# A change to a kernel

A Trainium2 kernel in raw Bass. Each change is traced through the code before it is run; then its result is given, and at the end why.

## The inputs

From the reference program:

~~~python
kernel_name = 'mk_early_fusion_embed_d2_tok_img1024_r4_2883b9'
~~~

The reference program's inputs, by name, type and shape:

~~~text
x: float32 [32, 96, 96, 3]
x_txt: int32 [32, 32]
L0_tok_W_proj: float32 [256, 768]
L0_tok_b_proj: float32 [256]
L0_tok_pos_emb: float32 [36, 256]
L0_txt_weights: float32 [1026, 256]
L0_attn_ln_gamma: float32 [256]
L0_attn_ln_beta: float32 [256]
L0_attn_Wq: float32 [32, 32]
L0_attn_bq: float32 [32]
L0_attn_Wk: float32 [32, 32]
L0_attn_bk: float32 [32]
L0_attn_Wv: float32 [32, 32]
L0_attn_bv: float32 [32]
L0_attn_Wp: float32 [32, 32]
L0_attn_u_bias: float32 [8, 32]
L0_attn_v_bias: float32 [8, 32]
L0_attn_Wo: float32 [256, 256]
L0_attn_bo: float32 [256]
L0_ffn_w1: float32 [1024, 256]
L0_ffn_conv_w: float32 [1024, 1, 3]
L0_ffn_conv_b: float32 [1024]
L0_ffn_w2: float32 [256, 1024]
L1_attn_qkv_w: float32 [48, 256]
L1_attn_qkv_b: float32 [48]
L1_attn_proj_w: float32 [256, 256]
L1_attn_proj_b: float32 [256]
L1_ffn_Wr: float32 [8, 256]
L1_ffn_br: float32 [8]
L1_ffn_W1: float32 [8, 1024, 256]
L1_ffn_b1: float32 [8, 1024]
L1_ffn_W2: float32 [8, 256, 1024]
L1_ffn_b2: float32 [8, 256]
~~~

## The kernel

This version passes the check below. Parts that the changes do not touch are left out, as marked.

~~~python
import numpy as np
import concourse.bass as bass
from concourse import mybir
from contextlib import ExitStack
F32 = mybir.dt.float32
BF16 = mybir.dt.bfloat16
I32 = mybir.dt.int32
U32 = mybir.dt.uint32
ALU = mybir.AluOpType
ACT = mybir.ActivationFunctionType
AX = mybir.AxisListType
RED = bass.bass_isa.ReduceOp
P = 128
B, S_IMG, S_TXT = 32, 36, 32
S = S_IMG + S_TXT
NTOK = B * S
D = 256
C = D // P
TILES = NTOK // P
# ... lines 20 to 41 left out
E = 8
MAX_TILES = (NTOK + E * (P - 1)) // P
DOWN_AFTER = 4
EPS = 1e-5
MAGIC = 1.5 * 2.0 ** 23
# ... lines 47 to 65 left out
def program(nc, a, out):
    ctx = ExitStack()
    with ctx:
        def sb(name, shape, dt=F32):
            return ctx.enter_context(nc.sbuf_tensor(name, shape, dt))
# ... lines 71 to 73 left out
        hT_t = sb("hT", [P, C * NTOK])
        yT_t = sb("yT", [P, C * NTOK])
# ... lines 76 to 130 left out
        r = Region(yT_t, 0, C * NTOK)
        tok_i = r.take([NTXT], I32, TAB)
# ... lines 133 to 152 left out
        qstep = sb("qstep", [P, TILES])
        qinv = sb("qinv", [P, TILES])
        r = Region(tm_t, 0, TILES * D)
        kbd = [r.take([C, HC * S]) for _ in range(DEEP)]
        qu = [r.take([C, S]) for _ in range(DEEP)]
        yst = [r.take([C, S]) for _ in range(DEEP)]
        qv = r.take([C, S])
        ctxn = r.take([H, DH], parts=S)
        ctxT = r.take([C, S])
        r = last_experts()
        pbd = r.take([C, HC * SP1])
        posp = [r.take([C, HC * SP1], parts=S) for _ in range(2)]
        poss = [r.take([C, HC * S], parts=S) for _ in range(2)]
        sx = [r.take([H, S], parts=S) for _ in range(2)]
        pr = [r.take([H, S], parts=S) for _ in range(2)]
        prT = r.take([H, S], parts=S)
        vaug = [r.take([H, DH + 1], parts=S) for _ in range(2)]
        rz = r.take([H], parts=S)
        mx = [r.take([H], parts=S) for _ in range(2)]
        r = Region(moe_w, DIAG_SLOT * WE, (DIAG_SLOT + 1) * WE)
        pe_bd = r.take([C, HC * SP1])
        wp_bd = r.take([P])
        r = last_experts()
        sv = [r.take([FJ, GN]) for _ in range(2)]
        si = r.take([FJ, GN], BF16)
        uu = [r.take([GB, S + 2]) for _ in range(len(UP_BANKS))]
        tt = {j: r.take([GB, S]) for j in range(FJ) if j not in PE_CHUNKS}
        am = [r.take([GN]) for _ in range(2)]
        r = Region(moe_w, DIAG_SLOT * WE, (DIAG_SLOT + 1) * WE)
        diag = r.take([len(PE_CHUNKS), 3, P])
        mr = [r.take([GN]) for _ in range(2)]
        mi = [r.take([GN]) for _ in range(2)]
        fo = [r.take([C, GN]) for _ in range(2)]
        ziT = yT_t[:, 0:NTOK].bitcast(BF16).rearrange("p (c n) -> p c n", c=C)
        rsb = yT_t[:, NTOK:2 * NTOK]
        wqkv = sb("wqkv", [P, C * 3 * HS])
        wqkv_v = wqkv[:, :].rearrange("p (c n) -> p c n", c=C)
        bq1 = sb("bq1", [HS, 1])
        bk1 = sb("bk1", [HS, 1])
        bv1 = sb("bv1", [S, HS])
        pj = sb("pj", [HS, D])
        pjb = sb("pjb", [P, C])
        cmask = sb("cmask", [S, S])
        pj_raw = carve_pj = Region(moe_w, RAW_SLOT * WE, (RAW_SLOT + 1) * WE).take([D, NREP], parts=HS)
        r = Region(tm_t, 0, TILES * D)
        y7 = [r.take([C, GN]) for _ in range(2)]
        q7 = [r.take([GN], parts=HS) for _ in range(2)]
        k7 = [r.take([GN], parts=HS) for _ in range(2)]
        v7 = [r.take([GB, HS], parts=S) for _ in range(2)]
        w7 = [r.take([GB, S], parts=S) for _ in range(2)]
        o7 = [r.take([GN], parts=HS) for _ in range(2)]
        wr = sb("wr", [P, C * E])
        br = sb("br", [P, E])
        lg = sb("lg", [P, TILES * E])
        lgv = lg[:, :].rearrange("p (t e) -> p t e", e=E)
        z3 = hT_t[:, :].rearrange("p (t d) -> p t d", t=TILES)
        r = Region(yT_t, 0, C * NTOK)
        zTs = [r.take([C, 2 * P]) for _ in range(2)]
        oh = r.take([TILES, E])
        ohb = r.take([TILES, E], BF16)
        rt = r.take([TILES, E])
        rcol = r.take([TILES])
        rev = r.take([E])
        thr = r.take([E, TILES])
        cmp_ = r.take([E, TILES])
        cntp = r.take([E])
        cntb = r.take([E], BF16)
        nt = r.take([E])
        tend = r.take([E])
        tst = r.take([E])
        it24 = r.take([MAX_TILES, E])
        te = r.take([MAX_TILES])
        triu = r.take([P], BF16)
# ... lines 226 to 231 stand in the diff
        r = Region(yT_t, 0, C * NTOK)
        xt = [r.take([D]) for _ in range(2)]
        xT = [r.take([D]) for _ in range(2)]
        h1 = r.take([FF])
        hTm = r.take([FJ, P])
        ysb = [r.take([D]) for _ in range(2)]
        b1s = [r.take([FJ]) for _ in range(2)]
        GATH = 6
        fg = z3
        ps = ctx.enter_context(nc.psum_tensor("ps", [P, 8, PSUM_W], F32))
        scr = [nc.dram_tensor(f"shift{i}", [H, S * SP1], F32, kind="Internal").ap() for i in range(2)]
        xs = nc.dram_tensor("sorted_rows", [MAX_TILES * P, D], F32, kind="Internal").ap()
        ys = nc.dram_tensor("sorted_out", [MAX_TILES * P, D], F32, kind="Internal").ap()
        (pool_past, sync_past, ld_emb, ld_txt, ld_ln, ld_at, ld_w12, ld_ff, ld_a1, ld_pj, ld_rt, ld_b2, ld_pe, ld_moe, ld_moe5, ld_moe467,
         consts, iotas, txt_step, posb_ok, emb_mm, emb_out, txt_mm, txt_out,
         ln_staged, ln_tokps, ln_tok, ln_bn, ln_ba, ln_mv, ln_ve, ln_rstd, ln_z, ln_zT, ln_out,
         q_z, q_amax, q_step, q_inv, q_mul, q_diag, q_bps,
         wq_abs, wq_sum, wq_mean, wq_inv, wq_a, wq_b, wq_done, pj_done) = [sem(n) for n in (
             "pool_past sync_past ld_emb ld_txt ld_ln ld_at ld_w12 ld_ff ld_a1 ld_pj ld_rt ld_b2 ld_pe ld_moe ld_moe5 ld_moe467 "
             "consts iotas txt_step posb_ok emb_mm emb_out txt_mm txt_out "
             "ln_staged ln_tokps ln_tok ln_bn ln_ba ln_mv ln_ve ln_rstd ln_z ln_zT ln_out "
             "q_z q_amax q_step q_inv q_mul q_diag q_bps "
             "wq_abs wq_sum wq_mean wq_inv wq_a wq_b wq_done pj_done").split()]
        (at_bias, at_pbps, at_pbd, at_y, at_qkps, at_qkv, at_vps, at_v, at_posps, at_posp, at_cps, at_s, at_mx,
         at_sub, at_p, at_pTps, at_pT, at_ctxps, at_rz, at_ctx, at_ctxTps, at_ctxT, at_wops, at_res, at_ones) = [
             sem(n) for n in (
                 "at_bias at_pbps at_pbd at_y at_qkps at_qkv at_vps at_v at_posps at_posp at_cps at_s at_mx "
                 "at_sub at_p at_pTps at_pT at_ctxps at_rz at_ctx at_ctxTps at_ctxT at_wops at_res at_ones").split()]
        (ff_pad, ff_diag, ff_cv, ff_mm, ff_u, ff_t1, ff_t2, ff_t3, ff_s, ff_am, ff_red, ff_mr, ff_mi, ff_mul, ff_si, ff_ops,
         ff_fo, ff_fo_free, ff_res) = [sem(n) for n in (
             "ff_pad ff_diag ff_cv ff_mm ff_u ff_t1 ff_t2 ff_t3 ff_s ff_am ff_red ff_mr ff_mi ff_mul ff_si ff_ops "
             "ff_fo ff_fo_free ff_res").split()]
        (a1_y, a1_qps, a1_kps, a1_q, a1_k, a1_vps, a1_v, a1_wps, a1_w, a1_ops, a1_o, a1_pps, a1_res) = [
            sem(n) for n in (
                "a1_y a1_qps a1_kps a1_q a1_k a1_vps a1_v a1_wps a1_w a1_ops a1_o a1_pps a1_res").split()]
        (z_kept, rt_c, rt_lgps, rt_lg, rt_step, rt_cntps, rt_pos, rt_te, rt_pps, rt_cb, sc_zero, sc_rows,
         mo_b1, mo_xTps, mo_xT, mo_h1ps, mo_h1a, mo_h1b, mo_hTps, mo_hTa, mo_hTb, mo_yps, mo_y,
         fin_add, fin_out, st_zero) = [
            sem(n) for n in (
                "z_kept rt_c rt_lgps rt_lg rt_step rt_cntps rt_pos rt_te rt_pps rt_cb sc_zero sc_rows "
                "mo_b1 mo_xTps mo_xT mo_h1ps mo_h1a mo_h1b mo_hTps mo_hTa mo_hTb mo_yps mo_y "
                "fin_add fin_out st_zero").split()]
        ld_patch = [sem(f"ld_patch{i}") for i in range(EG)]
        at_out = [sem(f"at_out{i}") for i in range(2)]
        at_in = [sem(f"at_in{i}") for i in range(2)]
        mo_xin = [sem(f"mo_xin{i}") for i in range(2)]
        mo_yout = [sem(f"mo_yout{i}") for i in range(2)]
        fin_in = [sem(f"fin_in{i}") for i in range(GATH)]
        block = ctx.enter_context(nc.Block())
        def tokps(par):
            return ps[:, par, :]
        def zTps(par):
            return ps[:, 2 + par, :]
        def pairs_then_last(e, step, last):
            step(0, 0, 2)
            step(1, 1, 2)
            with e.Fori(1, PAIRS // 2) as i:
                step(2 * i, 0, 2)
                step(2 * i + 1, 1, 2)
            last(PAIRS, 0, 1)
        def on_pe(g, j):
            return g * len(PE_CHUNKS) + sum(c <= j for c in PE_CHUNKS)
        def on_dve(g, j):
            return g * (FJ - len(PE_CHUNKS)) + sum(c <= j for c in range(FJ) if c not in PE_CHUNKS)
        def batches(e, part, order):
            def step(i, q):
                for name, lag in order:
                    b, turn = DEEP * i + q - lag, (DEEP // 2) * i + (q - lag) // 2
                    if not isinstance(b, int) or 0 <= b < B:
                        part[name](b, (q - lag) % DEEP, turn)
            for s in range(2 * DEEP):
                step(s // DEEP, s % DEEP)
            with e.Fori(2, B // DEEP) as i:
                for q in range(DEEP):
                    step(i, q)
            for s in range(B, B + LAG):
                step(s // DEEP, s % DEEP)
        @block.sync
        def _(sp):
            sp.dma_start(wproj, a["w_proj"]).then_inc(ld_emb, 16)
            for g in range(EG):
                sp.dma_start(patches[:, g], a["patches"][:, g]).then_inc(ld_patch[g], 16)
                if g == 0:
                    sp.dma_start(posb, a["pos"]).then_inc(ld_emb, 16)
                    sp.dma_start(bproj[:, :], a["b_proj"]).then_inc(ld_emb, 16)
            sp.dma_start(w1raw, a["w1"]).then_inc(ld_w12, 16)
            sp.dma_start(w2raw, a["w2"]).then_inc(ld_w12, 16)
            for t, n in ((gamma, "gamma"), (beta, "beta")):
                sp.dma_start(t[:, :], a[n]).then_inc(ld_ln, 16)
            for t, n in ((bqu, "u_bias"), (bqv, "v_bias"), (wsum[:, 0:1], "bq"), (bk0, "bk"), (bv0, "bv"),
                         (bo0, "bo"), (wq_bd, "wq"), (wk_bd, "wk"), (wv_bd, "wv"), (wo, "wo")):
                sp.dma_start(t[:, :], a[n]).then_inc(ld_at, 16)
            for t, n in ((convw, "conv_w"), (convb, "conv_b")):
                sp.dma_start(t[:, :], a[n]).then_inc(ld_ff, 16)
            for t, n in ((wqkv, "wqkv"), (bq1, "bq1"), (bk1, "bk1"), (bv1, "bv1"), (pjb, "pjb")):
                sp.dma_start(t[:, :], a[n]).then_inc(ld_a1, 16)
            for t, n in ((wr, "wr"), (br, "br"), (b1, "b1")):
                sp.dma_start(t[:, :], a[n]).then_inc(ld_rt, 16)
            for e in range(W_EARLY):
                sp.dma_start(moe_w[:, e * WE:(e + 1) * WE], a["moe_w"][:, e]).then_inc(ld_moe, 16)
            def scores_back(b, q, turn):
                par = q % 2
                wait(sp, at_s, b - 1)
                sp.sem_inc(sync_past, 1)
                sp.wait_ge(at_out[par], 16 * turn + 16)
                sp.dma_start(poss[par].rearrange("p a (h c) -> p (a h) c", c=S),
                             scr[par][:, S:S + S * S].rearrange("h (i c) -> i h c", c=S)).then_inc(at_in[par], 16)
            def scores_out(b, q, turn):
                par = q % 2
                wait(sp, at_in[par], 16 * turn)
                sp.sem_inc(sync_past, 1)
                sp.wait_ge(at_posp, b + 1)
                sp.dma_start(scr[par].rearrange("h (i c) -> i h c", c=SP1),
                             posp[par].rearrange("p a (h c) -> p (a h) c", c=SP1)).then_inc(at_out[par], 16)
            batches(sp, {"back": scores_back, "out": scores_out}, [("back", 2), ("out", 1)])
            sp.wait_ge(st_zero, 1)
            for n in range(3):
                k = MAX_TILES // 3 * P
                sp.dma_start(xs[n * k:(n + 1) * k, :].rearrange("(p t) d -> p (t d)", p=P),
                             zeros).then_inc(sc_zero, 16)
            sp.wait_ge(sc_zero, 48)
            sp.dma_start(pj_raw, a["pj"]).then_inc(ld_pj, 16)
            sp.wait_ge(pj_done, 1)
            sp.dma_start(moe_w[:, RAW_SLOT * WE:(RAW_SLOT + 1) * WE], a["moe_w"][:, RAW_SLOT]).then_inc(ld_moe5, 16)
            sp.wait_ge(ff_res, GROUPS)
            for e in (DIAG_SLOT, *range(RAW_SLOT + 1, E)):
                sp.dma_start(moe_w[:, e * WE:(e + 1) * WE], a["moe_w"][:, e]).then_inc(ld_moe467, 16)
            sp.dma_start(b2[:, :], a["b2"]).then_inc(ld_b2, 16)
            def rows_in(i, par):
                wait(sp, mo_xTps, i - 1)
                sp.dma_start(xt[par], xs[bass.ds(i * P, P), :]).then_inc(mo_xin[par], 16)
            def rows_out(i, par):
                sp.wait_ge(mo_y, i + 1)
                sp.dma_start(ys[bass.ds(i * P, P), :], ysb[par]).then_inc(mo_yout[par], 16)
            sp.wait_ge(sc_rows, 16 * TILES)
            rows_in(0, 0)
            rows_in(1, 1)
            with sp.Fori(0, MAX_TILES // 2 - 1) as i:
                for par in range(2):
                    rows_in(2 * i + 2 + par, par)
                    rows_out(2 * i + par, par)
            rows_out(MAX_TILES - 2, 0)
            rows_out(MAX_TILES - 1, 1)
            for t in range(TILES):
                sp.wait_ge(fin_add, t + 1)
                sp.dma_start(out[t * P:(t + 1) * P, :], tm[:, t]).then_inc(fin_out, 16)
            sp.wait_ge(fin_out, 16 * TILES)
        @block.gpsimd
        def _(gp):
            gp.iota(gidx, [[1, NTXT]], base=0, channel_multiplier=0,
                    allow_small_or_imprecise_dtypes=True).then_inc(iotas, 1)
            gp.iota(base.rearrange("p (b s) -> p b s", b=B), [[S_TXT, B], [0, S_TXT]], base=0,
                    channel_multiplier=0, allow_small_or_imprecise_dtypes=True).then_inc(iotas, 1)
            gp.iota(pid[:, :], [[0, 1]], base=0, channel_multiplier=1,
                    allow_small_or_imprecise_dtypes=True).then_inc(iotas, 1)
            gp.memset(ident[:, :], 0.0).then_inc(consts, 1)
            gp.memset(onesf[:, :], 1.0).then_inc(consts, 1)
            gp.memset(neg_half[:, :], -0.5).then_inc(consts, 1)
            gp.memset(hmask[:, :], 1.0).then_inc(consts, 1)
            gp.memset(cmask[:, :], 1.0).then_inc(consts, 1)
            gp.wait_ge(consts, 5)
            gp.affine_select(out=ident[:, :], in_=ident[:, :], compare_op=ALU.not_equal, fill=1.0,
                             base=0, pattern=[[-1, P]], channel_multiplier=1).then_inc(consts, 1)
            gp.affine_select(out=cmask[:, :], in_=cmask[:, :], compare_op=ALU.is_ge, fill=0.0,
                             base=0, pattern=[[1, S]], channel_multiplier=-1).then_inc(consts, 1)
            gp.affine_select(out=hmask[:, :], in_=hmask[:, :], compare_op=ALU.is_ge, fill=0.0,
                             base=0, pattern=[[-DH, HC]], channel_multiplier=1).then_inc(consts, 1)
            gp.wait_ge(consts, 8)
            gp.affine_select(out=hmask[:, :], in_=hmask[:, :], compare_op=ALU.is_ge, fill=0.0,
                             base=DH - 1, pattern=[[DH, HC]], channel_multiplier=-1).then_inc(consts, 1)
            gp.tensor_copy(identb[:, :], ident[:, :]).then_inc(consts, 1)
            def past(gp):
                gp.sem_inc(pool_past, 1)
            def ln_rstd_all(k):
                for part, (lo, hi) in enumerate(PARTS):
                    n = 2 * k + part + 1
                    gp.wait_ge(ln_mv, n)
                    if k == 0:
                        gp.tensor_scalar(ve[:, lo:hi], var[:, lo:hi], 1.0 + EPS, EPS * EPS,
                                         ALU.mult, ALU.add).then_inc(ln_ve, 1)
                    else:
                        gp.tensor_scalar(ve[:, lo:hi], var[:, lo:hi], EPS, None, ALU.add).then_inc(ln_ve, 1)
                    gp.wait_ge(ln_ve, n)
                    gp.tensor_tensor(rstd[:, lo:hi], ve[:, lo:hi], neg_half[:, lo:hi], ALU.pow).then_inc(ln_rstd, 1)
            ln_rstd_all(0)
            for par in range(2):
                gp.memset(vaug[par][:, :, DH:DH + 1], 1.0).then_inc(at_ones, 1)
            def y_slice(b, q, turn):
                wait(gp, at_vps, b - 3)
                gp.tensor_copy(yst[q], yT[:, :, bass.ds(b * S, S)]).then_inc(at_y, 1)
            def weight_sums(b, q, turn):
                if isinstance(b, int) and b == 2:
                    for n in range(2):
                        gp.wait_ge(wq_abs, n + 1)
                        gp.partition_all_reduce(wsum[:, 2 + n:3 + n], w1m[:, n:n + 1], P,
                                                RED.add).then_inc(wq_sum, 1)
            def subtract_max(b, q, turn):
                gp.wait_ge(at_mx, b + 1)
                gp.tensor_tensor(sx[q % 2], sx[q % 2], mx[q % 2].unsqueeze(2).to_broadcast([S, H, S]),
                                 ALU.subtract).then_inc(at_sub, 1)
            gp.wait_ge(ln_out, LN_STEPS)
            batches(gp, {"y": y_slice, "sub": subtract_max, "weights": weight_sums},
                    [("y", 0), ("sub", 3), ("weights", 0)])
            gp.wait_ge(wq_done, 2)
            gp.memset(zeros, 0.0).then_inc(st_zero, 1)
            gp.wait_ge(ld_ff, 32)
            gp.wait_ge(at_pbd, 2)
            for n, j in enumerate(PE_CHUNKS):
                for k in range(3):
                    ins = gp.tensor_scalar(diag[:, n, k], ident[:, :], convw[:, 3 * j + k:3 * j + k + 1], None,
                                           ALU.mult)
            ins.then_inc(ff_diag, 1)
            ln_rstd_all(1)
            def step_diagonal(u, par, n):
                wait(gp, q_bps, u - 1)
                past(gp)
                for m in range(n):
                    ins = gp.tensor_tensor(stage[par][:, m * P:(m + 1) * P], ident[:, :],
                                           qstep[:, bass.ds(2 * u + m, 1)].to_broadcast([P, P]), ALU.mult)
                ins.then_inc(q_diag, 1)
            gp.wait_ge(q_step, 1)
            gp.wait_ge(ln_tokps, 2 * LN_STEPS)
            pairs_then_last(gp, step_diagonal, step_diagonal)
            for u in uu:
                gp.memset(u[:, :, 0:1], 0.0)
                gp.memset(u[:, :, S + 1:S + 2], 0.0).then_inc(ff_pad, 1)
            def quantise(g, par):
                gp.wait_ge(ff_am, g + 1)
                wait(gp, ff_fo, g - 1)
                past(gp)
                gp.partition_all_reduce(mr[par], am[par], P, RED.absmax).then_inc(ff_red, 1)
                gp.wait_ge(ff_red, g + 1)
                past(gp)
                gp.tensor_scalar(mr[par], mr[par], EPS, 1.0 / 127.0, ALU.max, ALU.mult).then_inc(ff_mr, 1)
                if isinstance(g, int) and g == GROUPS - 1:
                    return
                gp.wait_ge(ff_mi, g + 1)
                gp.tensor_tensor(sv[par], sv[par], mi[par].unsqueeze(1).to_broadcast([P, FJ, GN]),
                                 ALU.mult).then_inc(ff_mul, 1)
            def ff_add(g, par):
                gp.wait_ge(ff_fo, g + 1)
                gp.tensor_tensor(hT[:, :, bass.ds(g * GN, GN)], hT[:, :, bass.ds(g * GN, GN)], fo[par],
                                 ALU.add).then_inc(ff_res, 1)
                gp.wait_ge(ff_res, g + 1)
                gp.sem_inc(ff_fo_free, 1)
            gp.sem_inc(ff_fo_free, 2)
            quantise(0, 0)
            def two_groups(i):
                quantise(2 * i + 1, 1)
                ff_add(2 * i, 0)
                quantise(2 * i + 2, 0)
                ff_add(2 * i + 1, 1)
            two_groups(0)
            with gp.Fori(1, GROUPS // 2 - 1) as i:
                two_groups(i)
            quantise(GROUPS - 1, 1)
            ff_add(GROUPS - 2, 0)
            ff_add(GROUPS - 1, 1)
            ln_rstd_all(2)
            ln_rstd_all(3)
            gp.wait_ge(rt_lg, LN_STEPS)
            gp.iota(rev, [[-1, E]], base=E, channel_multiplier=0,
                    allow_small_or_imprecise_dtypes=True).then_inc(rt_c, 1)
            gp.iota(thr, [[0, E], [P, TILES]], base=0, channel_multiplier=0,
                    allow_small_or_imprecise_dtypes=True).then_inc(rt_c, 1)
            gp.iota(it24, [[1, MAX_TILES], [0, E]], base=0, channel_multiplier=0,
                    allow_small_or_imprecise_dtypes=True).then_inc(rt_c, 1)
            gp.memset(onesb, 1.0).then_inc(rt_c, 1)
            gp.wait_ge(rt_c, 4)
            gp.affine_select(out=triu, in_=onesb, compare_op=ALU.is_gt, fill=0.0, base=0,
                             pattern=[[1, P]], channel_multiplier=-1).then_inc(rt_c, 1)
            gp.wait_ge(rt_pos, 1)
            gp.wait_ge(z_kept, LN_STEPS)
            gp.wait_ge(sc_zero, 48)
            for t in range(TILES):
                gp.indirect_dma_start(xs, bass.IndirectOffsetOnAxis(ap=posu[:, t:t + 1], axis=0),
                                      z3[:, t], None).then_inc(sc_rows, 16)
            def bias_slice(i, par):
                e = gp.value_load(tei[0:1, bass.ds(i, 1)], min_val=0, max_val=E - 1)
                wait(gp, mo_hTa, i - 1)
                wait(gp, mo_hTb, i - 1)
                past(gp)
                gp.tensor_copy(b1s[par], b1[:, bass.ds(e * FJ, FJ)]).then_inc(mo_b1, 1)
            gp.wait_ge(rt_te, 1)
            bias_slice(0, 0)
            bias_slice(1, 1)
            with gp.Fori(1, MAX_TILES // 2) as i:
# ... lines 519 to 526 stand in the diff
                                      bass.IndirectOffsetOnAxis(ap=posu[:, t:t + 1], axis=0)
                                      ).then_inc(fin_in[t % GATH], 16)
        @block.scalar
        def _(act):
            act.dma_start(tok_i, a["x_txt"]).then_inc(ld_txt, 16)
            act.dma_start(tab, a["table"]).then_inc(ld_emb, 16)
            act.dma_start(wp_bd, a["wp"]).then_inc(ld_pe, 16)
            act.dma_start(pe_bd, a["pe_bd"]).then_inc(ld_pe, 16)
            for m in range(4):
                c, half = m // 2, m % 2
                act.wait_ge(txt_mm, m + 1)
                dst = hT[:, c].rearrange("p (b s) -> p b s", s=S)[:, half * B // 2:(half + 1) * B // 2, S_IMG:S]
                act.activation(dst, ps[:, 4 + m, 0:PSUM_W].rearrange("p (b s) -> p b s", s=S_TXT),
                               ACT.Copy).then_inc(txt_out, 1)
            for c in range(C):
                act.wait_ge(at_pbps, c + 1)
                act.activation(pbd[:, c], ps[:, 4 + c, 0:HC * SP1], ACT.Copy).then_inc(at_pbd, 1)
            def evac_tok(k):
                def step(u, par, n):
                    g = k * LN_STEPS + u
                    act.wait_ge(ln_tokps, g + 1)
                    act.activation(tm_t[:, bass.ds(u * 2 * D, n * D)], tokps(par)[:, 0:n * D],
                                   ACT.Copy).then_inc(ln_tok, 1)
                pairs_then_last(act, step, step)
            def evac_zT(k):
                def step(u, par, n):
                    g = k * LN_STEPS + u
                    act.wait_ge(ln_zT, g + 1)
                    w = n * P
                    if k == 0:
                        for c in range(C):
                            ins = act.activation(yT[:, c, bass.ds(u * 2 * P, w)], zTps(par)[:, c * w:(c + 1) * w],
                                                 ACT.Identity, bias=beta[:, c:c + 1], scale=gamma[:, c:c + 1])
                    elif k == 1:
                        src = zTps(par).bitcast(BF16)[:, 0:C * w].rearrange("p (c n) -> p c n", c=C)
                        act.activation(ziT[:, :, bass.ds(u * 2 * P, w)], src, ACT.Copy)
                        act.wait_ge(q_bps, u + 1)
                        ins = act.activation(rsb[:, bass.ds(u * 2 * P, w)], ps[:, 4 + par, 0:w], ACT.Copy,
                                             scale=w1m[:, 0:1])
                    elif k == 2:
                        src = zTps(par)[:, 0:C * w].rearrange("p (c n) -> p c n", c=C)
                        ins = act.activation(yT[:, :, bass.ds(u * 2 * P, w)], src, ACT.Copy)
                    else:
                        wait(act, rt_lgps, u - 1)
                        src = zTps(par)[:, 0:C * w].rearrange("p (c n) -> p c n", c=C)
                        ins = act.activation(zTs[par][:, :, 0:w], src, ACT.Copy)
                    ins.then_inc(ln_out, 1)
                    if k == 3:
                        act.activation(hT_t[:, bass.ds(u * 2 * D, n * D)], z[par][:, 0:n * D],
                                       ACT.Copy).then_inc(z_kept, 1)
                pairs_then_last(act, step, step)
            act.wait_ge(ld_ln, 32)
            act.wait_ge(emb_out, EG * C)
            evac_tok(0)
            evac_zT(0)
            def exps(b, q, turn):
                act.wait_ge(at_sub, b + 1)
                wait(act, at_pTps, b - 1)
                act.activation(pr[q % 2], sx[q % 2], ACT.Exp, scale=1.0 / D ** 0.5).then_inc(at_p, 1)
            def evac_v(b, q, turn):
                act.wait_ge(at_vps, b + 1)
                wait(act, at_ctxps, b - 1)
                act.activation(vaug[q % 2][:, :, 0:DH], ps[0:S, 1, 0:D].rearrange("p (h d) -> p h d", h=H),
                               ACT.Copy).then_inc(at_v, 1)
            def evac_ctxT(b, q, turn):
                act.wait_ge(at_ctxTps, b + 1)
                wait(act, at_wops, b)
                act.activation(ctxT, ps[:, 0, 0:C * S].rearrange("p (c n) -> p c n", c=C), ACT.Identity,
                               bias=bv0[:, 0:1]).then_inc(at_ctxT, 1)
            def evac_pT(b, q, turn):
                act.wait_ge(at_pTps, b + 1)
                wait(act, at_ctxps, b)
                act.activation(prT.rearrange("p (a h) c -> p a (h c)", a=C), ps[0:S, 6:8, 0:HC * S],
                               ACT.Copy).then_inc(at_pT, 1)
# ... lines 601 to 687 left out
            with act.Fori(1, MAX_TILES // 2 - 1) as i:
                expert_step(2 * i, 0)
                expert_step(2 * i + 1, 1)
            expert_step(MAX_TILES - 2, 0)
            expert_step(MAX_TILES - 1, 1, more=False)
        @block.vector
        def _(dve):
# ... lines 695 to 704 left out
            step(dve.scalar_tensor_tensor(sepv, tokf, 4.0, gidx, ALU.is_equal, ALU.mult))
# ... lines 706 to 708 left out
            step(dve.scalar_tensor_tensor(padv, tokf, 1.0, padv, ALU.is_equal, ALU.mult))
# ... lines 710 to 716 left out
            step(dve.scalar_tensor_tensor(runs, runs, 1.0, runp, ALU.add, ALU.mult))
# ... lines 718 to 733 left out
            def ternary_part(b, q, turn):
# ... lines 735 to 743 left out
                elif b == 2:
                    dve.wait_ge(wq_sum, 2)
                    dve.tensor_scalar(w1m[:, :], wsum[:, 2:4], 1.0 / (D * FF), EPS, ALU.mult,
# ... lines 747 to 749 left out
                elif b == 3:
                    dve.wait_ge(wq_inv, 1)
                    for n, raw in enumerate((w1raw, w2raw)):
                        dve.tensor_scalar(raw, raw, wsum[:, n:n + 1], MAGIC, ALU.mult, ALU.add).then_inc(wq_a, 1)
                elif b in (4, 5):
                    dve.wait_ge(wq_a, n + 1)
                    dve.tensor_scalar(raw, raw, -MAGIC, -1.0, ALU.add, ALU.max).then_inc(wq_b, 1)
# ... lines 757 to 771 left out
            def moments(k, part):
# ... lines 773 to 780 left out
                dve.scalar_tensor_tensor(m[:, 3], m[:, 1], 0.25, m[:, 1], ALU.mult, ALU.mult)
                dve.tensor_scalar(mean[:, lo:hi], m[:, 2], 0.5, None, ALU.mult).then_inc(ln_ba, 1)
                dve.wait_ge(ln_ba, n + 2)
                dve.scalar_tensor_tensor(var[:, lo:hi], m[:, 0], 1.0 / D, m[:, 3], ALU.mult,
# ... lines 785 to 801 left out
            def normalise(k):
                def step(u, par, n):
# ... lines 804 to 807 left out
                    for m in range(n):
                        t = 2 * u + m
                        dst = z[par][:, m * D:(m + 1) * D]
                        ins = dve.tensor_scalar(dst, tm_t[:, bass.ds(t * D, D)], mean[:, bass.ds(t, 1)],
                                                rstd[:, bass.ds(t, 1)], ALU.subtract, ALU.mult)
# ... lines 813 to 830 left out
            def norm_ctx(b, q, turn):
# ... lines 832 to 836 left out
                dve.tensor_tensor(ctxn, c_ps[:, :, 0:DH], rz.unsqueeze(2).to_broadcast([S, H, DH]),
                                  ALU.mult).then_inc(at_ctx, 1)
            def evac_qk(b, q, turn):
# ... lines 840 to 845 left out
                for c in range(C):
                    k_ps = ps[:, 0, (C + c) * S:(C + c + 1) * S]
                    ins = dve.scalar_tensor_tensor(
                        kbd[q][:, c].rearrange("p (h n) -> p h n", h=HC),
                        k_ps.unsqueeze(1).to_broadcast([P, HC, S]), bk0[:, 0:1],
                        hmask[:, :].unsqueeze(2).to_broadcast([P, HC, S]), ALU.add, ALU.mult)
# ... lines 852 to 875 left out
            def z_tiles(i, n):
                for m in range(n):
                    t = 4 * i + m
                    x = tm_t[:, bass.ds(t * D, D)]
                    dve.tensor_scalar(x, x, mean[:, bass.ds(t, 1)], rstd[:, bass.ds(t, 1)],
                                      ALU.subtract, ALU.mult).then_inc(q_z, 1)
# ... lines 882 to 889 left out
            dve.tensor_scalar(qstep[:, :], amax[:, :], EPS, 1.0 / 127.0, ALU.max, ALU.mult).then_inc(q_step, 1)
# ... lines 891 to 893 left out
            def quant_step(u, par, n):
                g = LN_STEPS + u
                for m in range(n):
                    t = 2 * u + m
                    x = tm_t[:, bass.ds(t * D, D)]
                    ins = dve.tensor_scalar(x, x, qinv[:, bass.ds(t, 1)], MAGIC, ALU.mult, ALU.add)
# ... lines 900 to 902 left out
                dve.tensor_scalar(zb[par][:, 0:n * D], tm_t[:, bass.ds(u * 2 * D, n * D)], -MAGIC, None,
# ... lines 904 to 906 left out
            def dequant(g, j):
# ... lines 908 to 913 left out
                dve.tensor_tensor(uu[j % 4][:, :, 1:S + 1], ps[:, UP_BANKS[j % 4], 0:GN].rearrange("p (b s) -> p b s", b=GB),
                                  rsb[:, bass.ds(g * GN, GN)].rearrange("p (b s) -> p b s", b=GB),
                                  ALU.mult).then_inc(ff_u, 1)
            def taps(g, j):
                n = on_dve(g, j)
                dve.wait_ge(ff_t1, n)
                dve.scalar_tensor_tensor(tt[j], uu[j % 4][:, :, 0:S], convw[:, 3 * j:3 * j + 1], tt[j],
                                         ALU.mult, ALU.add).then_inc(ff_t2, 1)
                dve.wait_ge(ff_t2, n)
                dve.scalar_tensor_tensor(tt[j], uu[j % 4][:, :, 2:S + 2], convw[:, 3 * j + 2:3 * j + 3], tt[j],
                                         ALU.mult, ALU.add).then_inc(ff_t3, 1)
# ... lines 925 to 931 left out
            def round_si(g, gpar):
                dve.wait_ge(ff_mul, g + 1)
                wait(dve, ff_ops, g)
                dve.tensor_scalar(si, sv[gpar], MAGIC, -MAGIC, ALU.add, ALU.add).then_inc(ff_si, 1)
            def ff_out(g, gpar):
                dve.wait_ge(ff_ops, g + 1)
                wait(dve, ff_fo_free, g + 1)
                for c in range(C):
                    ins = dve.scalar_tensor_tensor(fo[gpar][:, c], ps[:, 4 + c, 0:GN], w1m[:, 1:2], mr[gpar],
                                                   ALU.mult, ALU.mult)
# ... lines 942 to 980 left out
            dve.tensor_tensor(sv[1], sv[1], mi[1].unsqueeze(1).to_broadcast([P, FJ, GN]),
                              ALU.mult).then_inc(ff_mul, 1)
# ... lines 983 to 1000 left out
            def y_group(g, par):
                dve.tensor_copy(y7[par], yT[:, :, bass.ds(g * GN, GN)]).then_inc(a1_y, 1)
            def evac_v7(g, par):
                dve.wait_ge(a1_vps, g + 1)
                wait(dve, a1_ops, g - 1)
                dve.tensor_tensor(v7[par], ps[0:S, 2, 0:GB * HS].rearrange("p (b d) -> p b d", b=GB),
                                  bv1[:, :].unsqueeze(1).to_broadcast([S, GB, HS]), ALU.add).then_inc(a1_v, 1)
            def mask7(g, par):
                dve.wait_ge(a1_wps, g + 1)
                dve.tensor_tensor(w7[par], ps[0:S, 3, 0:GN].rearrange("p (b n) -> p b n", b=GB),
                                  cmask[:, :].unsqueeze(1).to_broadcast([S, GB, S]), ALU.mult).then_inc(a1_w, 1)
            def add7(g, par):
                dve.wait_ge(a1_pps, g + 1)
                for c in range(C):
                    dst = hT[:, c, bass.ds(g * GN, GN)]
                    ins = dve.scalar_tensor_tensor(dst, ps[:, 5 + c, 0:GN], pjb[:, c:c + 1], dst,
                                                   ALU.add, ALU.add)
                ins.then_inc(a1_res, 1)
            def step7(s, par, more=True):
                mask7(s - 1, 1 - par)
                evac_v7(s, par)
                if more:
                    y_group(s + 1, 1 - par)
                add7(s - 1, 1 - par)
            dve.wait_ge(ln_out, 3 * LN_STEPS)
            y_group(0, 0)
            y_group(1, 1)
            dve.wait_ge(ld_a1, 80)
            evac_v7(0, 0)
            step7(1, 1)
            with dve.Fori(1, GROUPS // 2 - 1) as i:
                for par in range(2):
                    step7(2 * i + par, par)
            step7(GROUPS - 2, 0)
            step7(GROUPS - 1, 1, more=False)
            mask7(GROUPS - 1, 1)
            add7(GROUPS - 1, 1)
            dve.wait_ge(a1_res, GROUPS)
            gather_stats(3)
            dve.wait_ge(ln_staged, 4 * LN_STEPS)
            normalise(3)
            dve.wait_ge(ld_rt, 48)
            dve.wait_ge(rt_lgps, LN_STEPS)
            dve.tensor_tensor(lgv, ps[:, 4, 0:TILES * E].rearrange("p (t e) -> p t e", e=E),
                              br[:, :].unsqueeze(1).to_broadcast([P, TILES, E]), ALU.add).then_inc(rt_lg, LN_STEPS)
            n[0] = 0
            def rstep(ins):
                n[0] += 1
                ins.then_inc(rt_step, 1)
                dve.wait_ge(rt_step, n[0])
            dve.wait_ge(rt_c, 5)
            dve.wait_ge(rt_lg, LN_STEPS)
            rstep(dve.tensor_reduce(rcol, lgv, AX.X, ALU.max))
            rstep(dve.tensor_tensor(rt, lgv, rcol.unsqueeze(2).to_broadcast([P, TILES, E]), ALU.is_equal))
            rstep(dve.tensor_tensor(rt, rt, rev.unsqueeze(1).to_broadcast([P, TILES, E]), ALU.mult))
            rstep(dve.tensor_reduce(rcol, rt, AX.X, ALU.max))
            rstep(dve.tensor_tensor(oh, rev.unsqueeze(1).to_broadcast([P, TILES, E]),
                                    rcol.unsqueeze(2).to_broadcast([P, TILES, E]), ALU.is_equal))
            dve.tensor_copy(ohb, oh)
            rstep(dve.tensor_reduce(cntp, oh.rearrange("p t e -> p e t"), AX.X, ALU.add))
            dve.tensor_copy(cntb, cntp).then_inc(rt_cb, 1)
            dve.wait_ge(rt_cntps, 1)
            rstep(dve.tensor_copy(nt, ps[:, 5, 0:E]))
            rstep(dve.tensor_tensor(cmp_, nt.unsqueeze(2).to_broadcast([P, E, TILES]), thr, ALU.is_gt))
            rstep(dve.tensor_reduce(nt, cmp_, AX.X, ALU.add))
            rstep(dve.tensor_tensor_scan(tend, onesf[:, 0:E], nt, 0.0, ALU.mult, ALU.add))
            rstep(dve.tensor_tensor(tst, tend, nt, ALU.subtract))
            rstep(dve.tensor_scalar(tst, tst, float(P), None, ALU.mult))
            dve.wait_ge(rt_pps, 1)
            rstep(dve.tensor_tensor(rt, ps[:, 6, 0:TILES * E].rearrange("p (t e) -> p t e", e=E),
                                    tst.unsqueeze(1).to_broadcast([P, TILES, E]), ALU.add))
            rstep(dve.tensor_tensor(rt, rt, oh, ALU.mult))
            rstep(dve.tensor_reduce(rcol, rt, AX.X, ALU.add))
# ... lines 1074 to 1079 stand in the diff
                wait(dve, mo_hTps, i)
                dve.tensor_copy(h1[:, PSUM_W:FF], ps[:, 1, :]).then_inc(mo_h1b, 1)
            def relu_b(i, par):
                dve.wait_ge(mo_hTps, i + 1)
                dve.wait_ge(mo_b1, i + 1)
                for j in range(FJ // 2, FJ):
                    ins = dve.tensor_scalar(hTm[:, j], ps[:, 3, (j - FJ // 2) * P:(j - FJ // 2 + 1) * P],
                                            b1s[par][:, j:j + 1], 0.0, ALU.add, ALU.max)
                ins.then_inc(mo_hTb, 1)
            def out_y(i, ii, par):
                e = dve.value_load(tei[0:1, bass.ds(i, 1)], min_val=0, max_val=E - 1)
                dve.wait_ge(mo_yps, i + 1)
                wait(dve, mo_yout[par], 16 * ii)
                dve.tensor_tensor(ysb[par], ps[:, 4 + par, 0:D], b2[:, bass.ds(e * D, D)],
                                  ALU.add).then_inc(mo_y, 1)
            dve.wait_ge(rt_te, 1)
            dve.wait_ge(ld_b2, 16)
            evac_h(0, 0)
            relu_b(0, 0)
            evac_h(1, 1)
            out_y(0, 0, 0)
            relu_b(1, 1)
            def two_tiles(i):
                for par in range(2):
                    s = 2 * i + par
                    evac_h(s, par)
                    out_y(s - 1, i + par - 1, 1 - par)
                    relu_b(s, par)
            two_tiles(1)
            with dve.Fori(2, MAX_TILES // 2) as i:
                two_tiles(i)
            out_y(MAX_TILES - 1, MAX_TILES // 2 - 1, 1)
            for t in range(TILES):
                dve.wait_ge(fin_in[t % GATH], 16 * (t // GATH + 1))
                dve.tensor_tensor(tm[:, t], tm[:, t], fg[:, t], ALU.add).then_inc(fin_add, 1)
        @block.tensor
        def _(pe):
            pe.wait_ge(ld_emb, 64)
            for g in range(EG):
                pe.wait_ge(ld_patch[g], 16)
                for c in range(C):
                    m = g * C + c
                    wait(pe, emb_out, m - 3)
                    for k in range(KP):
                        ins = pe.matmul(ps[:, m % 4, 0:EGN], wproj[:, k, c * P:(c + 1) * P],
                                        patches[:, g, k], start=(k == 0), stop=(k == KP - 1))
                    ins.then_inc(emb_mm, 1)
            pe.wait_ge(txt_step, 11)
            for m in range(4):
                c, half = m // 2, m % 2
                pe.matmul(ps[:, 4 + m, 0:PSUM_W], tab[:, c * P:(c + 1) * P],
                          sepv[:, half * PSUM_W:(half + 1) * PSUM_W], start=True, stop=True).then_inc(txt_mm, 1)
            pe.wait_ge(ld_pe, 32)
            pe.wait_ge(txt_out, 4)
            for c in range(C):
                pe.matmul(ps[:, 4 + c, 0:HC * SP1], wp_bd, pe_bd[:, c], start=True, stop=True).then_inc(at_pbps, 1)
            def to_tokens(k):
                def step(u, par, n):
                    g = k * LN_STEPS + u
                    pe.wait_ge(ln_staged, g + 1)
                    wait(pe, ln_tok, g - 1)
                    for m in range(n):
                        for c in range(C):
                            ins = pe.transpose(tokps(par)[:, m * D + c * P:m * D + (c + 1) * P],
                                               stage[par][:, c * n * P + m * P:c * n * P + (m + 1) * P],
                                               ident[:, :])
                    ins.then_inc(ln_tokps, 1)
                if k != 2:
                    pairs_then_last(pe, step, step)
                else:
                    for u in range(DOWN_AFTER):
                        step(u, u % 2, 2)
                    down(GROUPS - 1)
# ... lines 1153 to 1395 left out
            def up_e(i, par):
                e = pe.value_load(tei[0:1, bass.ds(i, 1)], min_val=0, max_val=E - 1)
# ... lines 1398 to 1415 left out
            def down_e(i, par):
                e = pe.value_load(tei[0:1, bass.ds(i, 1)], min_val=0, max_val=E - 1)
# ... lines 1418 to 1445 left out
            with pe.Fori(2, MAX_TILES // 2 - 1) as i:
                two_tiles(i)
            s = MAX_TILES - 2
            up_e(s, 0)
            down_e(s - 1, 1)
            rows_T(s + 1, MAX_TILES // 2 - 1, 1)
# ... lines 1452 to 1456 left out
def lay_out(i):
# ... lines 1458 to 1461 left out
    def heads(w):
        m = np.zeros((P, P), w.dtype)
# ... lines 1464 to 1470 left out
    pe = np.zeros((S, D), np.float32)
    pe[:, 0::2] = np.sin(pos * div)
    pe[:, 1::2] = np.cos(pos * div)
    pe_bd = np.zeros((P, C, HC, SP1), np.float32)
# ... lines 1475 to 1517 left out
def kernel(**inputs):
# ... lines 1519 to 1527 left out
    out = nc.dram_tensor("out_rows", (NTOK, D), F32, kind="ExternalOutput").ap()
# ... lines 1529 to 1531 left out
~~~

## The check

Each version is built for the chip and then run in the instruction-level simulator with its race detector on. The run must end, and the outputs must be finite and agree with the reference within bounds. A version can fail by a data race, a semaphore race, a deadlock, NaN or inf, wrong values, a read of memory that it has not written, or a refusal by the build. The simulator fills memory that was never written with NaN and refuses most reads of bytes that still belong to an earlier tile. The race detector takes semaphore waits and drains, with what follows from them, as order. Queue order serves between TensorE's matmuls and transposes, except in the row-tile case below; on another engine it does not order a compute instruction's write after an earlier compute instruction's read, whatever the distance. It also counts as data races, when nothing orders them, two engines on one PSUM bank and 32-partition quadrant, reads included; two matmuls from different row tiles of one tiling mode into one bank and quadrant; and two Pool instructions in which different Q7 cores both read or both write the same 16 partitions, the cores being counted from each operand's start partition. A wait on an engine's compute instruction covers its earlier compute instructions. Most reads of SBUF or PSUM bytes last written under another tensor's name are refused, padding included.

## Change 1, to the kernel above

~~~diff
--- before.py
+++ after.py
@@ -226,6 +226,7 @@
         onesb = r.take([P], BF16)
         posu = sb("posu", [P, TILES], U32)
         tei = sb("tei", [1, MAX_TILES], I32)
+        used = sb("used", [1, 2], I32)
         zeros = Region(moe_w, RAW_SLOT * WE, (RAW_SLOT + 1) * WE).take([MAX_TILES // 3 * D])
         b2 = wi
         b1 = sb("b1", [P, E * FJ])
@@ -519,8 +520,11 @@
                 bias_slice(2 * i, 0)
                 bias_slice(2 * i + 1, 1)
             gp.wait_ge(sc_rows, 16 * TILES)
-            gp.wait_ge(mo_yout[0], 16 * MAX_TILES // 2)
-            gp.wait_ge(mo_yout[1], 16 * MAX_TILES // 2)
+            counts = [gp.value_load(used[0:1, par:par + 1], min_val=8 * (NTOK // P), max_val=8 * MAX_TILES)
+                      for par in range(2)]
+            for par in range(2):
+                gp.wait_ge(mo_yout[par], counts[par])
+            past(gp)
             for t in range(TILES):
                 wait(gp, fin_add, t - GATH + 1)
                 gp.indirect_dma_start(fg[:, t], None, ys,
@@ -1074,6 +1078,10 @@
             dve.tensor_copy(posu[:, :], rcol).then_inc(rt_pos, 1)
             rstep(dve.tensor_tensor(it24, it24, tend.unsqueeze(1).to_broadcast([P, MAX_TILES, E]), ALU.is_ge))
             rstep(dve.tensor_reduce(te, it24, AX.X, ALU.add))
+            for par in range(2):
+                rstep(dve.tensor_scalar(cntp[0:1, par:par + 1], tend[0:1, E - 1:E], 8.0, 8.0 * (1 - par), ALU.mult,
+                                        ALU.add))
+            dve.tensor_scalar(used[:, :], cntp[0:1, 0:2], 8.0 * MAX_TILES, None, ALU.min)
             dve.tensor_scalar(tei[:, :], te[0:1, :], float(E - 1), None, ALU.min).then_inc(rt_te, 1)
             def evac_h(i, par):
                 dve.wait_ge(mo_h1ps, i + 1)
~~~

### Trace

1. Hunks.
- Hunk 1 adds the SBUF tensor `used`, [1, 2] I32.
- Hunk 2 (Pool) replaces two constant waits on `mo_yout[0]` and `mo_yout[1]` by register waits loaded from `used`, then adds `past(gp)`, which increments `pool_past`. The gathers from `ys` into `fg` follow.
- Hunk 3 (DVE) adds two `rstep` writes into `cntp[0:1, par]` from `tend[0:1, 7]`, and a write of `used` ahead of the `tei` write that carries `rt_te`.

2. Constants. NTOK = 32·68 = 2176, TILES = 17, MAX_TILES = (2176 + 8·127)//128 = 24. The old wait is `16 * MAX_TILES // 2` = 192. `rows_out(i, par)` adds 16 per tile to `mo_yout[i % 2]`, twelve tiles per parity, which gives 192 and agrees.

3. Values in `used`. `nt` counts the thresholds 0, 128, … below each expert's count, so it is tiles per expert. `tend` is its running sum, and `tend[7]` = T is the number of occupied tiles, 17 ≤ T ≤ 24.
- `cntp[0]` = 8T + 8 and `cntp[1]` = 8T, both capped at 192.
- T = 21: tiles 0..20 hold 11 even and 10 odd tiles, needing 176 and 160. Computed: 176 and 168.
- T = 20: needed 160 and 160. Computed: 168 and 160.
- T = 23: needed 192 and 176. Computed: 192 and 184.
- T = 24: computed 200, capped to 192, and 192.
For every T below 24, one count is 8 above a multiple of 16. Both counts lie in [136, 192], inside the bounds `8 * (NTOK // P)` = 136 and 192.

4. DVE ordering. Is `cntp` overwritten before its reader ends? It was read by `tensor_copy(cntb, cntp)`, and many `rstep` waits on later DVE instructions follow, each covering earlier ones. `tend` is written under an `rstep`. Both new `cntp` writes are `rstep`s, so the write of `used` reads them after a wait. The fp32 to I32 output has the same form as the `tei` line, and the values are exact integers. Are `rt_step` counts shifted for another engine? The printed waits on it are only in `rstep`, driven by `n[0]`. PE lines 1153 to 1395 are left out, but the added steps come after all existing printed ones.

5. Pool's read of `used`. The write carries no increment, but the next DVE instruction does `.then_inc(rt_te, 1)`, and Pool runs `gp.wait_ge(rt_te, 1)` before `bias_slice(0, 0)`. A wait on an engine's compute instruction covers its earlier compute instructions, so both words are written under the name `used` before the load.

6. The wait on the odd count. Take T = 21 and `wait_ge(mo_yout[1], 168)`.
- Ten odd stores (tiles 1..19) give 160, and tile 21's store takes the semaphore from 160 to 176.
- The Trainium skill, "DMA: Bandwidth & Descriptors", states that a DMA's engines each post +1, that only the full 16 means the data landed, and that kernels should wait for multiples of 16. So 168 is met midway through a DMA.
- Which increments meet it? Stores of one parity are serialised: `out_y` does `wait(dve, mo_yout[par], 16 * ii)` before `mo_y`, and `rows_out` waits on `mo_y`. Tile 23's store cannot start before 176. So 161..176 come from tile 21's DMA alone, and reaching 168 implies tiles up to 19 are complete.
- The data needed is therefore covered, but the value is a partial count met by any 8 of 16 unordered engine increments. That is a semaphore hazard.

7. The aligned count. At T = 21, 176 on `mo_yout[0]` equals eleven serialised stores, tiles 0..20, an unambiguous value.

8. The gathers against the tail stores. `gp.indirect_dma_start(fg[:, t], None, ys, ...)` names all of `ys` as source. The stores of tiles 21, 22 and 23 are not fully waited for. The indices in `posu` fall only in tiles below T, so the bytes read are disjoint from those being written. A detector that tracks gathered rows finds nothing; one that tracks the whole pattern reports a DRAM race. The Trainium skill does not say which applies. Either way this comes after the wait of step 6.

9. Destination and remaining items. `fg` aliases `hT_t`, last read by the scatters, and `gp.wait_ge(sc_rows, 16 * TILES)` remains. The final add writes `tm`; whether expert tiles still in flight use `tm_t` depends on layout lines left out. `pool_past` has no printed waiter. All counts are at most 192 and are reached, so no hang arises.

10. Weighing. T = 24 needs nearly maximal padding in every expert and is improbable, so a misaligned wait is almost certain and is met first. The whole-tensor race of step 8 is possible and later. A pass requires tolerance of both. The forecast is a semaphore race at `gp.wait_ge(mo_yout[par], counts[par])`.

Verdict before the run: it fails with a semaphore race (chance of passing: 27 in 100).

### Result

The version failed with a semaphore race.

~~~text
SemaphoreRace: Pool (I-826) waits for semaphore $243 mo_yout0 >= 168, which can be met part-way through SP (I-258) (incremented it to 176): on hardware the wait may pass before all of it has landed.
~~~

## Trying a fix

Step 6 found it. The message's `mo_yout0 >= 168`, half of SP's store to 176, is step 3's T = 20 case: 8·20 + 8. Counts must be whole stores: 16·ceil(T/2) and 16·floor(T/2), minimum 128. The patch also gives the last two stores an end wait.

~~~diff
--- before.py
+++ after.py
@@ -378,4 +378,6 @@
                 sp.dma_start(out[t * P:(t + 1) * P, :], tm[:, t]).then_inc(fin_out, 16)
             sp.wait_ge(fin_out, 16 * TILES)
+            for par in range(2):
+                sp.wait_ge(mo_yout[par], 16 * MAX_TILES // 2)
         @block.gpsimd
         def _(gp):
@@ -521,5 +523,5 @@
                 bias_slice(2 * i + 1, 1)
             gp.wait_ge(sc_rows, 16 * TILES)
-            counts = [gp.value_load(used[0:1, par:par + 1], min_val=8 * (NTOK // P), max_val=8 * MAX_TILES)
+            counts = [gp.value_load(used[0:1, par:par + 1], min_val=16 * (TILES // 2), max_val=8 * MAX_TILES)
                       for par in range(2)]
             for par in range(2):
@@ -1080,7 +1082,8 @@
             rstep(dve.tensor_reduce(te, it24, AX.X, ALU.add))
             for par in range(2):
-                rstep(dve.tensor_scalar(cntp[0:1, par:par + 1], tend[0:1, E - 1:E], 8.0, 8.0 * (1 - par), ALU.mult,
+                rstep(dve.tensor_scalar(cntp[0:1, par:par + 1], tend[0:1, E - 1:E], 0.5, 0.25 - 0.5 * par, ALU.mult,
                                         ALU.add))
-            dve.tensor_scalar(used[:, :], cntp[0:1, 0:2], 8.0 * MAX_TILES, None, ALU.min)
+            rstep(dve.tensor_scalar(cntp[0:1, 0:2], cntp[0:1, 0:2], MAGIC, -MAGIC, ALU.add, ALU.add))
+            dve.tensor_scalar(used[:, :], cntp[0:1, 0:2], 16.0, 8.0 * MAX_TILES, ALU.mult, ALU.min)
             dve.tensor_scalar(tei[:, :], te[0:1, :], float(E - 1), None, ALU.min).then_inc(rt_te, 1)
             def evac_h(i, par):
~~~

Adding 0.25 or subtracting 0.25 before the `MAGIC` rounding gives ceil(T/2) and floor(T/2), so T = 20 yields 160 and 160. The next store of each parity follows a DVE wait for 160, so it cannot disturb the count. The end waits ask for 192, which is reached. The main risk is step 8: a detector that takes the gather as reading all of `ys` would report the tail stores as a data race. Chance of passing: 66 in 100.

The patched version passed the check.

The run confirms that whole-store counts close the reported race for the check; on a chip the patched version was not run. The patch cures the fault for the check and gives up no part of the change: Pool still waits only for the T occupied tiles. The run does not show that the hunk with SP's end waits is needed. Step 8's race was not reported.

## Why change 1 failed

The deciding rule is in the Trainium skill, "DMA: Bandwidth & Descriptors": only a DMA's full 16 means that its data has landed. Before the change Pool waited for 192 on each parity, twelve whole stores.

On a chip (not run) no harm follows from this wait: `out_y` waits `mo_yout[par], 16 * ii` before `mo_y`, so tile 20's store starts only after 160, and the part-landed store holds rows that `posu` does not index at T = 20.

On a chip. Only the checker objects to this; by the code and the pages no harm to the result on a chip follows (not run).

The trace in hindsight. The partial-count step decided it: step 3 computed "168 and 160" for T = 20, and step 6 applied the rule on DMA increments. Step 6 worked T = 21 on `mo_yout[1]`; the message shows the mirror case, T = 20 on `mo_yout0`. The result settles step 10's doubts: T was below 24, and the partial count is not tolerated. The patched version still gathers from `ys` without waiting for the stores of tiles T and above, and step 8's possible DRAM race was not reported in that run, which settles nothing about the chip. Steps 4 and 9 rested on left-out lines; step 10's "improbable" was a guess. Step 10 is also wrong that T = 24 needs nearly maximal padding in every expert: it needs 24·128 − 2176 = 896 padding rows of at most 8·127 = 1016, so seven experts may have 127 and the eighth only 7.

To carry over. When a constant wait on a DMA semaphore becomes a value computed at run time, evaluate the formula for odd and even counts and check that every result is a multiple of 16, a whole number of completed DMAs.
